# A change to a kernel

A Trainium2 kernel in raw Bass. Each change is traced through the code before it is run; then its result is given, and at the end why.

## The inputs

From the reference program:

~~~python
kernel_name = 'mk_gnn_preln_d1_gnn_r8_5e6148'
~~~

The reference program's inputs, by name, type and shape:

~~~text
x: float32 [12500, 32]
src: int32 [400000]
dst: int32 [400000]
edge_attr_16: float32 [400000, 16]
edge_type_8: int32 [400000]
node_type_4: int32 [12500]
L0_gnn_hetero_w: float32 [4, 32, 32]
L0_gnn_hetero_b: float32 [4, 32]
L0_gnn_edge_type_emb: float32 [8, 16]
L0_gnn_edge_attr_w: float32 [16, 16]
L0_gnn_att_w: float32 [96, 1]
L0_gnn_lin_w: float32 [48, 32]
~~~

## The kernel

This version passes the check below. Parts that the changes do not touch are left out, as marked.

~~~python
import concourse.bass as bass
from concourse import mybir
from contextlib import ExitStack
N_NODES = 12500
N_EDGES = 400000
F_IN = 32
F_EDGE = 16
N_NODE_TYPES = 4
N_EDGE_TYPES = 8
SLOPE = 0.2
P = 128
EPP = N_EDGES // P
NPP = -(-N_NODES // P)
N_PAD = P * NPP
T = 25
CHUNKS = EPP // T
U = 5
ITERS = CHUNKS // U
BLOCK = 5
BPC = T // BLOCK
N_BLOCKS = N_EDGES // BLOCK
NO_ROWS = 10
DIGITS = (98, 4, 4, 8, 8)
DIGIT_AT = (0, 98, 102, 106, 114)
KD = sum(DIGITS)
LO = 128
PICK_T = 4
PICKS = -(-T // PICK_T)
TS = (4, 3, 4, 3, 4)
TS_BEFORE = (0, 4, 7, 11, 14)
TS_ITER = sum(TS)
TSM = max(TS)
SEL = CHUNKS * TSM
G = 5
TG = T // G
YW = F_IN + 2
NG = 7
GN = NPP // NG
VW = F_IN + 1
RW = F_IN + 3
META = 2 * T + 1
BIG = 3.0e38
OUT_OF = -float(2 ** 126)
ROUND = 12582912.0
N7 = 7
NODE_ITERS = NPP // N7
WARM_UP = 14
MB = N7 * N_NODE_TYPES
def gnn_kernel(nc, x, meta, dst_rows, dst_tmajor, type_tmajor, sel_src, row_edges, row_last, edge_attr_t, node_type,
               hetero_wT, hetero_bT, edge_type_emb, edge_attr_w, att_w, lin_w, out):
    fp32, bf16, i32 = mybir.dt.float32, mybir.dt.bfloat16, mybir.dt.int32
    ALU, ACT, AX = mybir.AluOpType, mybir.ActivationFunctionType, mybir.AxisListType
    ds = bass.ds
    table_dram = nc.dram_tensor("table_dram", (N_PAD, YW), fp32, kind="Internal").ap()
    digit_dram = nc.dram_tensor("digit_dram", (len(DIGITS), CHUNKS, T * P), bf16, kind="Internal").ap()
    score_dram = nc.dram_tensor("score_dram", (N_PAD,), fp32, kind="Internal").ap()
    sel_code_dram = nc.dram_tensor("sel_code_dram", (CHUNKS, TSM * P), mybir.dt.float16, kind="Internal").ap()
    rows_dram = nc.dram_tensor("rows_dram", (N_EDGES + N_PAD * BLOCK, RW), fp32, kind="Internal").ap()
    rows_pm = rows_dram[0:N_EDGES, :].rearrange("(p e) f -> p e f", p=P)
    rows_after = rows_dram[1:N_EDGES + 1, :].rearrange("(p e) f -> p e f", p=P)
# ... lines 61 to 63 left out
    with ctx:
        def sb(name, shape, dt=fp32):
            return ctx.enter_context(nc.sbuf_tensor(name, shape, dt))
        def sem(name):
            return ctx.enter_context(nc.semaphore(name))
        ident = sb("ident", [P, P])
        part = sb("part", [P, 1])
        free98 = sb("free98", [P, NPP])
        free128 = sb("free128", [P, P])
        half128 = sb("half128", [P, P])
        node_id = sb("node_id", [P, NPP])
        part_group = sb("part_group", [P, NG])
        group_row = sb("group_row", [MB, N7])
        group_sel = sb("group_sel", [MB, N7])
        types8 = sb("types8", [P, N_EDGE_TYPES])
# ... lines 79 to 88 left out
        emb_act = sb("emb_act", [P, N_EDGE_TYPES, F_EDGE])
        att_type = sb("att_type", [P, F_EDGE])
        type_score = sb("type_score", [P, N_EDGE_TYPES])
        parts = sb("parts", [P, 3, NG, VW * GN], bf16)
        x_sb = parts[:].rearrange("p k g m -> p (k g m)").bitcast(fp32)[:, 0:NPP * F_IN].rearrange(
            "p (n f) -> p n f", f=F_IN)
        h = sb("h", [P, NPP, F_IN])
        node_buf = sb("node_buf", [P, NPP * RW])
        table = node_buf[:, 0:NPP * YW].rearrange("p (n f) -> p n f", f=YW)
        def in_node_buf(at, shape, parts=P):
            size = shape[0] * shape[1]
            return node_buf[0:parts, at:at + size].rearrange("p (a b) -> p a b", b=shape[1])
        stat = sb("stat", [P, 4, NPP])
        ntype = sb("ntype", [P, NPP], i32)
        ntype_f = sb("ntype_f", [P, NPP])
        tmask = sb("tmask", [P, NPP, N_NODE_TYPES])
        hm = [sb(f"hm{k}", [P, N7, P]) for k in range(2)]
        hmask = [sb(f"hmask{k}", [P, MB]) for k in range(2)]
        hmT = [sb(f"hmT{k}", [P, N7 * P]) for k in range(2)]
        maskT = [sb(f"maskT{k}", [MB, P]) for k in range(2)]
        s_node = sb("s_node", [P, NPP])
        s_full = sb("s_full", [P, LO])
# ... lines 111 to 119 left out
        dst_f = sb("dst_f", [P, EPP])
        hi_f = sb("hi_f", [P, EPP])
# ... lines 122 to 126 left out
        rows = [sb(f"rows{u}", [P, T, RW]) for u in range(U)]
# ... lines 128 to 147 left out
        sums = sb("sums", [P, VW, T + 1])
        sel_code = sb("sel_code", [P, SEL], mybir.dt.float16)
        sel_node = sb("sel_node", [P, SEL])
        code_sb = [dst_f[:, (NG + u) * (TSM * P // 2):(NG + u + 1) * (TSM * P // 2)].bitcast(mybir.dt.float16)
                   for u in range(U)]
        sel_onehot = dst_f[:, 0:NG * TSM * P // 2].bitcast(bf16).rearrange("p (g e) -> p g e", g=NG)
        sel_mask = sb("sel_mask", [P, TSM, GN])
        sel_prod = h[:].rearrange("p n f -> p (n f)")[:, T * NPP:T * NPP + VW * GN].rearrange("p (f n) -> p f n", n=GN)
        table_group = [table[:, g * GN:(g + 1) * GN, 0:VW].rearrange("p n f -> p f n") for g in range(NG)]
        part_rest = [b[:].rearrange("p a b -> p (a b)")[:, 0:VW * GN].rearrange("p (f n) -> p f n", n=GN)
                     for b in (*rows, *hm)]
        def part_of(k, g):
            return parts[:, k, g, :].rearrange("p (f n) -> p f n", n=GN)
        last_in_buf = [(buf.rearrange("p (n j f) -> p n j f", j=BLOCK, f=RW), n) for buf, n in (
            *((b[:].bitcast(fp32)[:, 0:9 * BLOCK * RW], 9) for b in hib_sb),
            (dst_f[:, 0:17 * BLOCK * RW], 17), (hi_f[:, 0:17 * BLOCK * RW], 17),
            (node_buf[:, 0:19 * BLOCK * RW], 19))][::-1]
        last_at = [sum(n for _, n in last_in_buf[0:k]) for k in range(len(last_in_buf) + 1)]
        is_node = hm[0][:].rearrange("p a b -> p (a b)")[:, 0:NPP * (BLOCK + 1)].rearrange("p (n j) -> p n j", j=BLOCK + 1)
        is_last = hm[1][:].rearrange("p a b -> p (a b)")[:, 0:NPP * BLOCK].rearrange("p (n j) -> p n j", j=BLOCK)
        no_rows = gath[0][:].rearrange("p a b -> p (a b)")[:, 0:NO_ROWS * RW].rearrange("p (n f) -> p n f", f=RW)
        sel_tmp = [h[:].rearrange("p n f -> p (n f)")[:, k * 2 * SEL:(k + 1) * 2 * SEL] for k in range(3)]
        differ = sb("differ", [P, P], bf16)
        sign_sums = sb("sign_sums", [P, NPP])
        sign_parts = sb("sign_parts", [P, 3, NPP], bf16)
# ... lines 173 to 188 left out
        scale = sb("scale", [P, 2, NPP])
# ... lines 190 to 197 left out
        def bank(name, n=1):
            return ctx.enter_context(nc.psum_tensor(name, [P, n, 512], fp32))
# ... lines 200 to 203 left out
        ps_sel = ps_misc
# ... lines 205 to 212 left out
        dve_step = sem("dve_step")
# ... lines 214 to 231 left out
        tab_sb = sem("tab_sb")
        table_out = sem("table_out")
# ... lines 234 to 241 left out
        codes_ready = sem("codes_ready")
        codes_out = sem("codes_out")
        code_in = [sem(f"code_in{u}") for u in range(U)]
        sel_first_ready = sem("sel_first_ready")
        sel_onehot_ready = sem("sel_onehot_ready")
        part_copied = sem("part_copied")
        rest_ready = sem("rest_ready")
        parts_ready = sem("parts_ready")
        sel_mm = sem("sel_mm")
        sel_read = sem("sel_read")
        gather_turns = sem("gather_turns")
# ... lines 253 to 255 left out
        gathered = [sem(f"gathered{u}") for u in range(U)]
# ... lines 257 to 305 left out
        out_done = sem("out_done")
        def count(n):
            return n + 1
        def selected(i, u):
            return i * TS_ITER + TS_BEFORE[u]
        def start_at_one(eng, *sems):
            for s in sems:
                eng.sem_inc(s, 1)
        def is_unsorted(eng):
            eng.wait_ge(unsorted_ready, 1)
            return eng.value_load(unsorted_i[0:1, 0:1], min_val=0, max_val=1)
        block = ctx.enter_context(nc.Block())
        @block.sync
        def _(sp):
            def load_hib(c, u):
                for k, (n, at) in enumerate(zip(DIGITS, DIGIT_AT)):
                    sp.dma_start(hib_sb[u][at:at + n, :], digit_dram[k, ds(c, 1), :].rearrange("a e -> (a e)")
                                 .partition_broadcast(n)).then_inc(hib_in[u], 16)
            def load_code(c, u):
                sp.dma_start(code_sb[u], sel_code_dram[ds(c, 1), :].rearrange("a e -> (a e)")
                             .partition_broadcast(P)).then_inc(code_in[u], 16)
            def load_attr(c, u):
                sp.dma_start(attr_sb[u][:], edge_attr_t[:, ds(c, 1), :].rearrange("k a m -> k (a m)")).then_inc(
                    attr_in[u], 16)
# ... lines 330 to 382 left out
            for u in range(U):
                sp.wait_ge(stored[u], 16 * ITERS + 1)
            flag = is_unsorted(sp)
            sp.wait_ge(sel_mm, count(ITERS * TS_ITER))
            sp.dma_start(x_sb, x).then_inc(x_in, 16)
            with sp.If(flag < 1):
                sp.dma_start(tails[:], rows_pm[:, EPP - 1, :]).then_inc(tails_in, 16)
# ... lines 390 to 405 left out
        def _(pool):
# ... lines 407 to 412 left out
            for tile, base, step, mult in ((part, 0, 0, 1), (free98, 0, 1, 0), (free128, 0, 1, 0),
                                           (node_id, 0, 1, NPP), (types8, 0, 1, 0),
                                           (group_row, 0, -N_NODE_TYPES, 1),
                                           (part_group, 0, P, 1)):
                nc.gpsimd.iota(tile[:], [[step, tile.shape[1]]], base=base, channel_multiplier=mult,
                               allow_small_or_imprecise_dtypes=True).then_inc(consts, 1)
            for k, pattern in enumerate(([[1, 4], [0, 32]], [[0, 4], [1, 4], [0, 8]], [[0, 16], [1, 8]])):
# ... lines 420 to 423 left out
            with pool.Fori(0, ITERS) as i:
                for u in range(U):
                    pool.wait_ge(meta_in[u], (i + 1) * 16)
                    pool.sem_inc(gather_turns, 1)
                    for t in range(T - TS[u]):
                        nc.gpsimd.indirect_dma_start(
                            gath[u][:, t, :], None, table_dram,
                            bass.IndirectOffsetOnAxis(ap=meta_sb[u][:, t:t + 1], axis=0)).then_inc(gathered[u], 16)
            for u in range(U):
                pool.wait_ge(stored[u], 16 * ITERS + 1)
            flag = is_unsorted(pool)
            with pool.If(flag < 1):
# ... lines 436 to 466 left out
        def _(act):
# ... lines 468 to 477 left out
            with act.Fori(0, NODE_ITERS // 2) as i:
                for k in range(2):
# ... lines 480 to 482 left out
                    for b, w in enumerate((4 * P, 3 * P)):
                        last = nc.scalar.copy(hmT[k][:, b * 4 * P:b * 4 * P + w], ps_hmT[k][:, b, 0:w])
                    last.then_inc(hmT_sb, 1)
            act.wait_ge(tab_sb, NODE_ITERS + 2)
            for g in range(NG):
                nc.scalar.copy(part_of(0, g), table_group[g]).then_inc(part_copied, 1)
            for g in range(NG):
                act.wait_ge(rest_ready, g + 1)
                nc.scalar.copy(part_of(1, g), part_rest[g]).then_inc(part_copied, 1)
            for g in range(NG):
                act.wait_ge(rest_ready, NG + g + 1)
                last = nc.scalar.copy(part_of(2, g), part_rest[g])
            last.then_inc(parts_ready, 1)
            act.wait_ge(parts_ready, 1)
            act.wait_ge(head_counted, 1)
            act.wait_ge(table_out, 16)
            def scale_attr(c):
                act.wait_ge(attr_mm, c + 1)
                act.wait_ge(eae_ready, count(c))
                nc.scalar.mul(eae_s, ps_attr[0:G * F_EDGE, :, 0:TG * P // 2], SLOPE).then_inc(eae_scaled, 1)
            def chunk(i, u, final):
                c = i * U + u
                act.wait_ge(places_ready, c + 1)
                act.wait_ge(signs_mm, count(c))
                for t in range(BPC):
                    nc.scalar.activation(sign_hi[:, t, :], half128[:], ACT.Sign, bias=hic[u][:, t:t + 1],
                                         scale=-1.0)
                    last = nc.scalar.activation(sign_lo[:, t, :], half128[:, 0:NPP], ACT.Sign,
                                                bias=loc[u][:, t:t + 1], scale=-1.0)
                last.then_inc(signs_ready, 1)
                act.wait_ge(args_ready, c + 1)
                nc.scalar.activation(wts[:], args[:], ACT.Exp).then_inc(exp_done, 1)
                act.wait_ge(stored[u], i * 16 + 1)
                nc.scalar.copy(rows[u][:, :, VW], mrun[:, 1:T + 1])
                nc.scalar.copy(rows[u][:, :, VW + 1], dstc[u][:, 1:T + 1])
                act.wait_ge(exp_done, c + 1)
                act.wait_ge(sums_ready, count(c))
                nc.scalar.copy(keep[:, :, 1:T + 1], wts[:, 1:2, :].broadcast_to([P, VW, T])).then_inc(
                    keep_ready, 1)
                if not final:
                    scale_attr(c + 1)
                act.wait_ge(sums_ready, count(c + 1))
                nc.scalar.copy(rows[u][:, :, 0:VW], sums[:, :, 1:T + 1].rearrange("p f t -> p t f")).then_inc(
                    rows_sums, 1)
                act.wait_ge(rows_sums, count(c + 1))
                act.dma_start(rows_pm[:, ds(c * T, T), :], rows[u][:]).then_inc(stored[u], 16)
            scale_attr(0)
            with act.Fori(0, ITERS - 1) as i:
                for u in range(U):
                    chunk(i, u, False)
            for u in range(U):
                chunk(ITERS - 1, u, u == U - 1)
            flag = is_unsorted(act)
            with act.If(flag < 1):
                act.wait_ge(targs_ready, 1)
# ... lines 538 to 545 left out
        def _(pe):
# ... lines 547 to 556 left out
            def transposes(n, k):
                pe.wait_ge(hm_ready, n + 1)
                if not isinstance(n, int) or n:
                    pe.wait_ge(hmT_sb, n)
                    pe.wait_ge(maskT_sb, n)
                nc.tensor.transpose(ps_msg[0:MB, k, 0:P], hmask[k][:], ident[:])
                for j in range(N7):
                    last = nc.tensor.transpose(ps_hmT[k][:, j // 4, j % 4 * P:(j % 4 + 1) * P], hm[k][:, j, :],
                                               ident[:])
                last.then_inc(hmT_mm, 1)
            def products(n, k):
                pe.wait_ge(hmT_sb, count(n + 1))
                pe.wait_ge(maskT_sb, count(n + 1))
                pe.wait_ge(tab_sb, n + 1)
                nc.tensor.matmul(ps_misc[:, k, 0:N7 * YW], maskT[k][:], node_b7[:].rearrange("p a b -> p (a b)"),
                                 start=True, stop=False)
                for j in range(N7):
                    last = nc.tensor.matmul(ps_misc[:, k, j * YW:(j + 1) * YW], hmT[k][:, j * P:(j + 1) * P],
                                            node_w[:], start=False, stop=(j == N7 - 1))
                last.then_inc(tab_mm, 1)
# ... lines 577 to 590 left out
            pe.wait_ge(falls_ready, 1)
            nc.tensor.matmul(ps_misc[:, 0, 0:1], before_me[:], falls[:, 0:1], start=True, stop=True).then_inc(
                falls_mm, 1)
            pe.wait_ge(s_parts, 1)
            pe.wait_ge(diag_in, 3 * G * 16)
            def select(i, u, j):
                pe.wait_ge(sel_onehot_ready if j else sel_first_ready, i * U + u + 1)
                pe.wait_ge(sel_read, count(selected(i, u) + (j - 1 if j > 1 else 0)))
                for g in range(NG):
                    for k in range(3):
                        last = nc.tensor.matmul(ps_sel[:, j % 2, 0:VW * GN], sel_onehot[:, g, j * P:(j + 1) * P],
                                                parts[:, k, g, :], start=(g == 0 and k == 0),
                                                stop=(g == NG - 1 and k == 2))
                last.then_inc(sel_mm, 1)
            def dst_scores(c, g):
                pe.wait_ge(onehot_ready, c + 1)
                pe.wait_ge(picked, count(c * PICKS + (g - 1 if g else 0)))
                for t in range(g * PICK_T, min(T, (g + 1) * PICK_T)):
                    j = t - g * PICK_T
                    for k in range(3):
                        last = nc.tensor.matmul(ps_pick[:, g % 2, j * LO:(j + 1) * LO],
                                                onehot[0:KD, t * P:(t + 1) * P], s_dst[0:KD, k, :],
                                                start=(k == 0), stop=(k == 2))
                last.then_inc(pick_mm, 1)
            def attr_product(i, u):
                pe.wait_ge(attr_in[u], (i + 1) * 16)
                for b in range(2):
                    last = nc.tensor.matmul(ps_attr[0:G * F_EDGE, b, 0:TG * P // 2], attr_w[:],
                                            attr_sb[u][:, b * (TG * P // 2):(b + 1) * (TG * P // 2)],
                                            start=True, stop=True)
                last.then_inc(attr_mm, 1)
            def chunk(i, u, final):
                c = i * U + u
                after = (i if u < U - 1 else i + 1, (u + 1) % U)
                dst_scores(c, 0)
                dst_scores(c, 1)
                if not final:
                    select(*after, 0)
                dst_scores(c, 2)
                dst_scores(c, 3)
                pe.wait_ge(eae_ready, count(c + 1))
                if not final:
                    attr_product(*after)
                pe.wait_ge(msg_added, count(c))
                pe.wait_ge(signs_summed, count(c + 1))
                eae_flat = eae.rearrange("k a b -> k (a b)")
                for g in range(TG):
                    last = nc.tensor.matmul(ps_msg[:, g // 3, g % 3 * G * VW:(g % 3 + 1) * G * VW],
                                            eae_flat[:, g * P:(g + 1) * P], msg_w[:], start=True, stop=True)
                last.then_inc(msg_mm, 1)
                for g in range(4, PICKS):
                    dst_scores(c, g)
                if not final:
                    select(*after, 1)
                    select(*after, 2)
                pe.wait_ge(signs_ready, c + 1)
                pe.wait_ge(msg_added, count(c + 1))
                for t in range(BPC):
                    last = nc.tensor.matmul(ps_signs, sign_hi[:, t, :], sign_lo[:, t, :], start=(t == 0),
                                            stop=(t == BPC - 1))
                last.then_inc(signs_mm, 1)
                if not final:
                    for j in range(3, TS[after[1]]):
                        select(*after, j)
            attr_product(0, 0)
            pe.wait_ge(parts_ready, 1)
            for j in range(TS[0]):
                select(0, 0, j)
            with pe.Fori(0, ITERS - 1) as i:
                for u in range(U):
                    chunk(i, u, False)
            for u in range(U):
                chunk(ITERS - 1, u, u == U - 1)
            pe.wait_ge(sign_parts_ready, 1)
            for k in range(3):
                last = nc.tensor.matmul(ps_misc[:, 1, 0:NPP], differ[:], sign_parts[:, k, :], start=(k == 0),
                                        stop=(k == 2))
            last.then_inc(differ_mm, 1)
            flag = is_unsorted(pe)
            with pe.If(flag < 1):
# ... lines 671 to 689 left out
        def _(dve):
# ... lines 691 to 694 left out
            def done(ins, at=0):
                steps[0] += 1
                ins.then_inc(dve_step, 1)
                dve.wait_ge(dve_step, at + steps[0])
            def step(ins):
                steps[0] += 1
                ins.then_inc(dve_step, 1)
                return steps[0]
            def need(k, at):
                dve.wait_ge(dve_step, at + k)
            def stage(own_steps):
                taken = [0]
                def stage_done(ins, at=0):
                    taken[0] += 1
                    ins.then_inc(own_steps, 1)
                    dve.wait_ge(own_steps, at + taken[0])
                return stage_done
            def dst_first(u):
                return dstc[u][:, 1:T + 1].rearrange("p (a b) -> p a b", b=BLOCK)[:, :, 0]
# ... lines 714 to 727 left out
                                           ALU.add).then_inc(places_ready, 1)
            v.memset(keep[:, :, 0:1], 0.0)
            v.memset(sums[:], 0.0).then_inc(zeros_ready, 1)
            v.memset(sign_sums[:], 0.0)
            v.memset(no_rows[:, :, 0:VW], 0.0)
            v.memset(no_rows[:, :, VW:VW + 1], -BIG)
            v.memset(no_rows[:, :, VW + 1:RW], -1.0).then_inc(node_rows_ready, 1)
# ... lines 735 to 760 left out
            v.tensor_tensor(node_b7[:], node_b[:].unsqueeze(1).broadcast_to([MB, N7, YW]),
                            group_sel[:].unsqueeze(2).broadcast_to([MB, N7, YW]), ALU.mult).then_inc(node_b7_ready, 1)
            def by_type(n, k):
                v.tensor_tensor(hm[k][:].rearrange("p n (k f) -> p n k f", f=F_IN),
                                h[:, ds(n * N7, N7), :].unsqueeze(2).broadcast_to([P, N7, N_NODE_TYPES, F_IN]),
                                tmask[:, ds(n * N7, N7), :].unsqueeze(3).broadcast_to([P, N7, N_NODE_TYPES, F_IN]),
                                ALU.mult)
                v.tensor_copy(hmask[k][:].rearrange("p (n k) -> p n k", k=N_NODE_TYPES),
                              tmask[:, ds(n * N7, N7), :]).then_inc(hm_ready, 1)
            def from_psum(n, k):
                dve.wait_ge(hmT_mm, n + 1)
                dve.wait_ge(tab_mm, n + 1)
                v.tensor_copy(maskT[k][:], ps_msg[0:MB, k, 0:P]).then_inc(maskT_sb, 1)
            def table_rows(n, k):
                dve.wait_ge(tab_mm, n + 3)
                v.tensor_scalar(table[:, ds(n * N7, N7), :],
                                ps_misc[:, k, 0:N7 * YW].rearrange("p (n f) -> p n f", f=YW), 1.0, None,
                                ALU.mult).then_inc(tab_sb, 1)
# ... lines 779 to 789 left out
            def div98(to, src):
                done(v.tensor_scalar(to, src, 1.0 / NPP, 0.5 / NPP - 0.5, ALU.mult, ALU.add))
                done(v.tensor_scalar(to, to, ROUND, ROUND, ALU.add, ALU.subtract))
            table_rows(NODE_ITERS - 2, 0)
            table_rows(NODE_ITERS - 1, 1)
            dve.wait_ge(tab_sb, NODE_ITERS + 2)
            done(v.memset(s_full[:], 0.0))
            v.tensor_copy(s_node[:], table[:, :, F_IN + 1]).then_inc(s_node_ready, 1)
            for g in range(NG):
                dve.wait_ge(part_copied, g + 1)
                v.tensor_tensor(part_rest[g], table_group[g], part_of(0, g), ALU.subtract).then_inc(rest_ready, 1)
            for g in range(NG):
                dve.wait_ge(part_copied, NG + g + 1)
                v.tensor_tensor(part_rest[g], part_rest[g], part_of(1, g), ALU.subtract).then_inc(rest_ready, 1)
            dve.wait_ge(dst_in, 32)
            dve.wait_ge(table_out, 16)
            for k, (shift, mask) in enumerate(((7, 127), (5, 3), (3, 3), (0, 7))):
# ... lines 807 to 884 left out
            done(v.tensor_copy(head_idx[:, 1:2], head[:, 5:6]))
            done(v.tensor_scalar(contrib[:], free128[:], part[:, 0:1], None, ALU.is_lt))
            done(v.scalar_tensor_tensor(contrib[:], rlast[:], redge[:, 0:1], contrib[:], ALU.is_equal, ALU.mult))
            def select_onehots(u, tiles, ready):
                for g in range(NG):
                    last = v.tensor_scalar(sel_onehot[:, g, tiles], code_sb[u][:, tiles], part_group[:, g:g + 1],
                                           None, ALU.is_equal)
                last.then_inc(ready, 1)
            def select_first(i, u):
                c = i * U + u
                dve.wait_ge(code_in[u], (i + 1) * 16)
                if not isinstance(c, int) or c:
                    dve.wait_ge(sel_mm, count(selected(i, u) - TS[u - 1] + 1))
                select_onehots(u, slice(0, P), sel_first_ready)
            def select_others(i, u):
                c = i * U + u
                dve.wait_ge(sel_mm, count(selected(i, u)))
                select_onehots(u, slice(P, TS[u] * P), sel_onehot_ready)
                return step(v.tensor_tensor(sel_mask[:], sel_node[:, ds(c * TSM, TSM)].unsqueeze(2).broadcast_to(
                    [P, TSM, GN]), free98[:, 0:GN].unsqueeze(1).broadcast_to([P, TSM, GN]), ALU.is_equal))
            def take_product(i, u, j):
                dve.wait_ge(sel_mm, count(selected(i, u) + j + 1))
                v.tensor_tensor(sel_prod, ps_sel[:, j % 2, 0:VW * GN].rearrange("p (f n) -> p f n", n=GN),
                                sel_mask[:, j:j + 1, :].broadcast_to([P, VW, GN]), ALU.mult).then_inc(sel_read, 1)
            def take_sum(i, u, j):
                dve.wait_ge(sel_read, count(selected(i, u) + j + 1))
                return step(v.tensor_reduce(gath[u][:, T - 1 - j, 0:VW], sel_prod, AX.X, ALU.add))
            def picks(c, g):
                dve.wait_ge(pick_mm, count(c * PICKS + g + 1))
                tiles = slice(g * PICK_T, min(T, (g + 1) * PICK_T))
                n = tiles.stop - tiles.start
                v.tensor_reduce(dscore[:, tiles], ps_pick[:, g % 2, 0:n * LO].rearrange("p (t m) -> p t m", m=LO),
                                AX.X, ALU.max).then_inc(picked, 1)
            def sum_signs(c):
                dve.wait_ge(signs_mm, count(c))
                dve.wait_ge(signs_summed, count(c))
                v.tensor_tensor(sign_sums[:], sign_sums[:], ps_signs, ALU.add).then_inc(signs_summed, 1)
            def dst_onehot(i, u):
                dve.wait_ge(hib_in[u], (i + 1) * 16 * len(DIGITS))
                v.tensor_scalar(onehot[0:KD, :], hib_sb[u][0:KD, :], row_code[0:KD, :], None, ALU.is_equal).then_inc(
                    onehot_ready, 1)
            def chunk(i, u, at, final):
# ... lines 927 to 934 left out
                dve.wait_ge(eae_scaled, c + 1)
                dve.wait_ge(msg_mm, count(c))
                v.tensor_tensor(eae, eae_s, ps_attr[0:G * F_EDGE, :, 0:TG * P // 2], ALU.max).then_inc(
                    eae_ready, 1)
                if not final:
                    k_sel = select_others(*after)
                    need(k_sel, at)
                    take_product(*after, 0)
                picks(c, 2)
                if not final:
                    take_sum(*after, 0)
                    if not isinstance(i, int) or c + 2 < CHUNKS:
                        select_first(i if u < U - 2 else i + 1, (u + 2) % U)
                for g in range(3, PICKS):
                    picks(c, g)
                if not final:
                    dst_onehot(*after)
                dve.wait_ge(gathered[u], (i + 1) * (16 * (T - TS[u])))
                dve.wait_ge(msg_mm, count(c + 1))
                v.tensor_tensor(msg[:, 0:3 * G, :], gath[u][:, 0:3 * G, 0:VW],
                                ps_msg[:, 0, 0:3 * G * VW].rearrange("p (t f) -> p t f", f=VW), ALU.add)
# ... lines 956 to 998 left out
                                     terms.rearrange("p f t -> p (f t)"), 0.0, ALU.mult,
                                     ALU.add).then_inc(sums_ready, 1)
                if not final:
                    for j in range(3, TS[after[1]]):
                        need(k_take, at)
                        take_product(*after, j)
                        k_take = take_sum(*after, j)
            dve.wait_ge(table_out, 16)
            select_first(0, 0)
            need(select_others(0, 0), 0)
            dst_onehot(0, 0)
            for j in range(TS[0]):
                take_product(0, 0, j)
                need(take_sum(0, 0, j), 0)
            select_first(0, 1)
            before = steps[0]
            STEPS = U * 12 + TS_ITER
            with dve.Fori(0, ITERS - 1) as i:
                for u in range(U):
                    chunk(i, u, i * STEPS, False)
# ... lines 1019 to 1060 left out
            with dve.If(flag >= 1):
# ... lines 1062 to 1064 left out
                STEPS = 14
# ... lines 1066 to 1125 left out
def kernel(x, src, dst, edge_attr_16, edge_type_8, node_type_4, L0_gnn_hetero_w, L0_gnn_hetero_b,
# ... lines 1127 to 1130 left out
    x, src, dst = np.asarray(x), np.asarray(src), np.asarray(dst)
    node_type, edge_type = np.asarray(node_type_4), np.asarray(edge_type_8)
    pad = N_PAD - N_NODES
    rows = dst.reshape(P, EPP)
    before = np.full((P, 1), -1, dst.dtype)
# ... lines 1136 to 1139 left out
    row_edges = np.stack([rows[:, 0], rows[:, -1], np.concatenate([none, rows[:-1, -1]]),
                          np.concatenate([rows[1:, 0], none])], axis=1)
    attr = np.asarray(edge_attr_16).reshape(P, CHUNKS, TG, G, F_EDGE).transpose(3, 4, 1, 2, 0)
    sel = src.reshape(P, CHUNKS, T)[:, :, :T - 1 - TSM:-1]
    arrays = {
        "x_in": np.concatenate([x, np.zeros((pad, F_IN), x.dtype)]).reshape(P, NPP, F_IN),
        "meta_in": meta,
# ... lines 1147 to 1163 left out
    for name in list(arrays):
        arrays[name] = np.ascontiguousarray(arrays[name])
        args.append(nc.dram_tensor(name, arrays[name].shape, mybir.dt.from_np(arrays[name].dtype),
                                   kind="ExternalInput").ap())
    out = nc.dram_tensor("out_dram", (P, NPP, F_IN), mybir.dt.float32, kind="ExternalOutput").ap()
# ... lines 1169 to 1172 left out
~~~

## The check

Each version is built for the chip and then run in the instruction-level simulator with its race detector on. The run must end, and the outputs must be finite and agree with the reference within bounds. A version can fail by a data race, a semaphore race, a deadlock, NaN or inf, wrong values, a read of memory that it has not written, or a refusal by the build. The simulator fills memory that was never written with NaN and refuses most reads of bytes that still belong to an earlier tile.

## Change 1, to the kernel above

~~~diff
--- before.py
+++ after.py
@@ -26,11 +26,8 @@
 LO = 128
 PICK_T = 4
 PICKS = -(-T // PICK_T)
-TS = (4, 3, 4, 3, 4)
-TS_BEFORE = (0, 4, 7, 11, 14)
-TS_ITER = sum(TS)
-TSM = max(TS)
-SEL = CHUNKS * TSM
+TS = 5
+SEL = CHUNKS * TS
 G = 5
 TG = T // G
 YW = F_IN + 2
@@ -54,7 +51,7 @@
     table_dram = nc.dram_tensor("table_dram", (N_PAD, YW), fp32, kind="Internal").ap()
     digit_dram = nc.dram_tensor("digit_dram", (len(DIGITS), CHUNKS, T * P), bf16, kind="Internal").ap()
     score_dram = nc.dram_tensor("score_dram", (N_PAD,), fp32, kind="Internal").ap()
-    sel_code_dram = nc.dram_tensor("sel_code_dram", (CHUNKS, TSM * P), mybir.dt.float16, kind="Internal").ap()
+    sel_code_dram = nc.dram_tensor("sel_code_dram", (CHUNKS, TS * P), mybir.dt.float16, kind="Internal").ap()
     rows_dram = nc.dram_tensor("rows_dram", (N_EDGES + N_PAD * BLOCK, RW), fp32, kind="Internal").ap()
     rows_pm = rows_dram[0:N_EDGES, :].rearrange("(p e) f -> p e f", p=P)
     rows_after = rows_dram[1:N_EDGES + 1, :].rearrange("(p e) f -> p e f", p=P)
@@ -72,7 +69,8 @@
         free128 = sb("free128", [P, P])
         half128 = sb("half128", [P, P])
         node_id = sb("node_id", [P, NPP])
-        part_group = sb("part_group", [P, NG])
+        minus_group = sb("minus_group", [P, NG])
+        one = sb("one", [P, 1])
         group_row = sb("group_row", [MB, N7])
         group_sel = sb("group_sel", [MB, N7])
         types8 = sb("types8", [P, N_EDGE_TYPES])
@@ -89,9 +87,8 @@
         emb_act = sb("emb_act", [P, N_EDGE_TYPES, F_EDGE])
         att_type = sb("att_type", [P, F_EDGE])
         type_score = sb("type_score", [P, N_EDGE_TYPES])
-        parts = sb("parts", [P, 3, NG, VW * GN], bf16)
-        x_sb = parts[:].rearrange("p k g m -> p (k g m)").bitcast(fp32)[:, 0:NPP * F_IN].rearrange(
-            "p (n f) -> p n f", f=F_IN)
+        sel_table = sb("sel_table", [P, NG, VW * GN])
+        x_sb = sel_table[:].rearrange("p g m -> p (g m)")[:, 0:NPP * F_IN].rearrange("p (n f) -> p n f", f=F_IN)
         h = sb("h", [P, NPP, F_IN])
         node_buf = sb("node_buf", [P, NPP * RW])
         table = node_buf[:, 0:NPP * YW].rearrange("p (n f) -> p n f", f=YW)
@@ -102,9 +99,10 @@
         ntype = sb("ntype", [P, NPP], i32)
         ntype_f = sb("ntype_f", [P, NPP])
         tmask = sb("tmask", [P, NPP, N_NODE_TYPES])
-        hm = [sb(f"hm{k}", [P, N7, P]) for k in range(2)]
+        hm_all = sb("hm_all", [P, 4 * N7 * P])
+        hm = [hm_all[:, k * N7 * P:(k + 1) * N7 * P].rearrange("p (n m) -> p n m", m=P) for k in range(2)]
         hmask = [sb(f"hmask{k}", [P, MB]) for k in range(2)]
-        hmT = [sb(f"hmT{k}", [P, N7 * P]) for k in range(2)]
+        hmT = [hm_all[:, (2 + k) * N7 * P:(3 + k) * N7 * P] for k in range(2)]
         maskT = [sb(f"maskT{k}", [MB, P]) for k in range(2)]
         s_node = sb("s_node", [P, NPP])
         s_full = sb("s_full", [P, LO])
@@ -148,25 +146,27 @@
         sums = sb("sums", [P, VW, T + 1])
         sel_code = sb("sel_code", [P, SEL], mybir.dt.float16)
         sel_node = sb("sel_node", [P, SEL])
-        code_sb = [dst_f[:, (NG + u) * (TSM * P // 2):(NG + u + 1) * (TSM * P // 2)].bitcast(mybir.dt.float16)
-                   for u in range(U)]
-        sel_onehot = dst_f[:, 0:NG * TSM * P // 2].bitcast(bf16).rearrange("p (g e) -> p g e", g=NG)
-        sel_mask = sb("sel_mask", [P, TSM, GN])
-        sel_prod = h[:].rearrange("p n f -> p (n f)")[:, T * NPP:T * NPP + VW * GN].rearrange("p (f n) -> p f n", n=GN)
+        code_sb = [dst_f[:, u * (TS * P // 2):(u + 1) * (TS * P // 2)].bitcast(mybir.dt.float16) for u in range(U)]
+        SW = TS * P
+        h_flat = h[:].rearrange("p n f -> p (n f)")
+        SIGN_W = BPC * (P + NPP) // 2
+        sel_parts = [[(0, 5, hm_all[:, 0:5 * SW]), (5, NG, dst_f[:, U * SW // 2:U * SW // 2 + 2 * SW])],
+                     [(0, 4, h_flat[:, 0:4 * SW]), (4, NG, hi_f[:, SIGN_W:SIGN_W + 3 * SW])]]
+        def sel_onehot(k, g):
+            g0, _, words = sel_parts[k][0] if g < sel_parts[k][0][1] else sel_parts[k][1]
+            return words[:, (g - g0) * SW:(g - g0 + 1) * SW]
+        sel_mask = sb("sel_mask", [P, TS, GN])
+        sel_prod = h_flat[:, 4 * SW:4 * SW + VW * GN].rearrange("p (f n) -> p f n", n=GN)
         table_group = [table[:, g * GN:(g + 1) * GN, 0:VW].rearrange("p n f -> p f n") for g in range(NG)]
-        part_rest = [b[:].rearrange("p a b -> p (a b)")[:, 0:VW * GN].rearrange("p (f n) -> p f n", n=GN)
-                     for b in (*rows, *hm)]
-        def part_of(k, g):
-            return parts[:, k, g, :].rearrange("p (f n) -> p f n", n=GN)
         last_in_buf = [(buf.rearrange("p (n j f) -> p n j f", j=BLOCK, f=RW), n) for buf, n in (
             *((b[:].bitcast(fp32)[:, 0:9 * BLOCK * RW], 9) for b in hib_sb),
             (dst_f[:, 0:17 * BLOCK * RW], 17), (hi_f[:, 0:17 * BLOCK * RW], 17),
             (node_buf[:, 0:19 * BLOCK * RW], 19))][::-1]
         last_at = [sum(n for _, n in last_in_buf[0:k]) for k in range(len(last_in_buf) + 1)]
-        is_node = hm[0][:].rearrange("p a b -> p (a b)")[:, 0:NPP * (BLOCK + 1)].rearrange("p (n j) -> p n j", j=BLOCK + 1)
-        is_last = hm[1][:].rearrange("p a b -> p (a b)")[:, 0:NPP * BLOCK].rearrange("p (n j) -> p n j", j=BLOCK)
+        is_node = hm[0].rearrange("p a b -> p (a b)")[:, 0:NPP * (BLOCK + 1)].rearrange("p (n j) -> p n j", j=BLOCK + 1)
+        is_last = hm[1].rearrange("p a b -> p (a b)")[:, 0:NPP * BLOCK].rearrange("p (n j) -> p n j", j=BLOCK)
         no_rows = gath[0][:].rearrange("p a b -> p (a b)")[:, 0:NO_ROWS * RW].rearrange("p (n f) -> p n f", f=RW)
-        sel_tmp = [h[:].rearrange("p n f -> p (n f)")[:, k * 2 * SEL:(k + 1) * 2 * SEL] for k in range(3)]
+        sel_tmp = [hm_all[:, 0:2 * SEL], hm_all[:, 2 * SEL:4 * SEL], h_flat[:, 0:2 * SEL]]
         differ = sb("differ", [P, P], bf16)
         sign_sums = sb("sign_sums", [P, NPP])
         sign_parts = sb("sign_parts", [P, 3, NPP], bf16)
@@ -242,11 +242,10 @@
         codes_ready = sem("codes_ready")
         codes_out = sem("codes_out")
         code_in = [sem(f"code_in{u}") for u in range(U)]
-        sel_first_ready = sem("sel_first_ready")
+        one_ready = sem("one_ready")
+        sel_dist_ready = sem("sel_dist_ready")
         sel_onehot_ready = sem("sel_onehot_ready")
-        part_copied = sem("part_copied")
-        rest_ready = sem("rest_ready")
-        parts_ready = sem("parts_ready")
+        sel_table_ready = sem("sel_table_ready")
         sel_mm = sem("sel_mm")
         sel_read = sem("sel_read")
         gather_turns = sem("gather_turns")
@@ -307,7 +306,7 @@
         def count(n):
             return n + 1
         def selected(i, u):
-            return i * TS_ITER + TS_BEFORE[u]
+            return (i * U + u) * TS
         def start_at_one(eng, *sems):
             for s in sems:
                 eng.sem_inc(s, 1)
@@ -383,7 +382,7 @@
             for u in range(U):
                 sp.wait_ge(stored[u], 16 * ITERS + 1)
             flag = is_unsorted(sp)
-            sp.wait_ge(sel_mm, count(ITERS * TS_ITER))
+            sp.wait_ge(sel_mm, count(CHUNKS * TS))
             sp.dma_start(x_sb, x).then_inc(x_in, 16)
             with sp.If(flag < 1):
                 sp.dma_start(tails[:], rows_pm[:, EPP - 1, :]).then_inc(tails_in, 16)
@@ -413,7 +412,7 @@
             for tile, base, step, mult in ((part, 0, 0, 1), (free98, 0, 1, 0), (free128, 0, 1, 0),
                                            (node_id, 0, 1, NPP), (types8, 0, 1, 0),
                                            (group_row, 0, -N_NODE_TYPES, 1),
-                                           (part_group, 0, P, 1)):
+                                           (minus_group, 0, -P, -1)):
                 nc.gpsimd.iota(tile[:], [[step, tile.shape[1]]], base=base, channel_multiplier=mult,
                                allow_small_or_imprecise_dtypes=True).then_inc(consts, 1)
             for k, pattern in enumerate(([[1, 4], [0, 32]], [[0, 4], [1, 4], [0, 8]], [[0, 16], [1, 8]])):
@@ -425,7 +424,7 @@
                 for u in range(U):
                     pool.wait_ge(meta_in[u], (i + 1) * 16)
                     pool.sem_inc(gather_turns, 1)
-                    for t in range(T - TS[u]):
+                    for t in range(T - TS):
                         nc.gpsimd.indirect_dma_start(
                             gath[u][:, t, :], None, table_dram,
                             bass.IndirectOffsetOnAxis(ap=meta_sb[u][:, t:t + 1], axis=0)).then_inc(gathered[u], 16)
@@ -485,22 +484,29 @@
                     last.then_inc(hmT_sb, 1)
             act.wait_ge(tab_sb, NODE_ITERS + 2)
             for g in range(NG):
-                nc.scalar.copy(part_of(0, g), table_group[g]).then_inc(part_copied, 1)
-            for g in range(NG):
-                act.wait_ge(rest_ready, g + 1)
-                nc.scalar.copy(part_of(1, g), part_rest[g]).then_inc(part_copied, 1)
-            for g in range(NG):
-                act.wait_ge(rest_ready, NG + g + 1)
-                last = nc.scalar.copy(part_of(2, g), part_rest[g])
-            last.then_inc(parts_ready, 1)
-            act.wait_ge(parts_ready, 1)
+                last = nc.scalar.copy(sel_table[:, g, :].rearrange("p (f n) -> p f n", n=GN), table_group[g])
+            last.then_inc(sel_table_ready, 1)
+            act.wait_ge(sel_table_ready, 1)
             act.wait_ge(head_counted, 1)
             act.wait_ge(table_out, 16)
             def scale_attr(c):
                 act.wait_ge(attr_mm, c + 1)
                 act.wait_ge(eae_ready, count(c))
                 nc.scalar.mul(eae_s, ps_attr[0:G * F_EDGE, :, 0:TG * P // 2], SLOPE).then_inc(eae_scaled, 1)
-            def chunk(i, u, final):
+            def select_onehots(i, u, k):
+                c = i * U + u
+                act.wait_ge(code_in[u], (i + 1) * 16)
+                if not isinstance(c, int) or c > 1:
+                    act.wait_ge(sel_mm, count((c - 1) * TS))
+                for g in range(NG):
+                    last = nc.scalar.activation(sel_onehot(k, g), code_sb[u], ACT.Abs,
+                                                bias=minus_group[:, g:g + 1])
+                last.then_inc(sel_dist_ready, 1)
+                act.wait_ge(sel_dist_ready, c + 1)
+                for _, _, near in sel_parts[k]:
+                    last = nc.scalar.activation(near, near, ACT.Relu, bias=one[:, 0:1], scale=-1.0)
+                last.then_inc(sel_onehot_ready, 1)
+            def chunk(i, u, k, final):
                 c = i * U + u
                 act.wait_ge(places_ready, c + 1)
                 act.wait_ge(signs_mm, count(c))
@@ -510,6 +516,8 @@
                     last = nc.scalar.activation(sign_lo[:, t, :], half128[:, 0:NPP], ACT.Sign,
                                                 bias=loc[u][:, t:t + 1], scale=-1.0)
                 last.then_inc(signs_ready, 1)
+                if not isinstance(c, int) or c + 2 < CHUNKS:
+                    select_onehots(i if u < U - 2 else i + 1, (u + 2) % U, k)
                 act.wait_ge(args_ready, c + 1)
                 nc.scalar.activation(wts[:], args[:], ACT.Exp).then_inc(exp_done, 1)
                 act.wait_ge(stored[u], i * 16 + 1)
@@ -527,11 +535,15 @@
                 act.wait_ge(rows_sums, count(c + 1))
                 act.dma_start(rows_pm[:, ds(c * T, T), :], rows[u][:]).then_inc(stored[u], 16)
             scale_attr(0)
-            with act.Fori(0, ITERS - 1) as i:
-                for u in range(U):
-                    chunk(i, u, False)
+            act.wait_ge(one_ready, 1)
+            select_onehots(0, 0, 0)
+            select_onehots(0, 1, 1)
+            with act.Fori(0, (ITERS - 1) // 2) as i:
+                for odd in range(2):
+                    for u in range(U):
+                        chunk(i * 2 + odd, u, (odd + u) % 2, False)
             for u in range(U):
-                chunk(ITERS - 1, u, u == U - 1)
+                chunk(ITERS - 1, u, u % 2, u == U - 1)
             flag = is_unsorted(act)
             with act.If(flag < 1):
                 act.wait_ge(targs_ready, 1)
@@ -593,14 +605,13 @@
                 falls_mm, 1)
             pe.wait_ge(s_parts, 1)
             pe.wait_ge(diag_in, 3 * G * 16)
-            def select(i, u, j):
-                pe.wait_ge(sel_onehot_ready if j else sel_first_ready, i * U + u + 1)
+            def select(i, u, j, k):
+                pe.wait_ge(sel_onehot_ready, i * U + u + 1)
                 pe.wait_ge(sel_read, count(selected(i, u) + (j - 1 if j > 1 else 0)))
                 for g in range(NG):
-                    for k in range(3):
-                        last = nc.tensor.matmul(ps_sel[:, j % 2, 0:VW * GN], sel_onehot[:, g, j * P:(j + 1) * P],
-                                                parts[:, k, g, :], start=(g == 0 and k == 0),
-                                                stop=(g == NG - 1 and k == 2))
+                    last = nc.tensor.matmul(ps_sel[:, j % 2, 0:VW * GN],
+                                            sel_onehot(k, g)[:, j * P:(j + 1) * P], sel_table[:, g, :],
+                                            start=(g == 0), stop=(g == NG - 1))
                 last.then_inc(sel_mm, 1)
             def dst_scores(c, g):
                 pe.wait_ge(onehot_ready, c + 1)
@@ -619,13 +630,13 @@
                                             attr_sb[u][:, b * (TG * P // 2):(b + 1) * (TG * P // 2)],
                                             start=True, stop=True)
                 last.then_inc(attr_mm, 1)
-            def chunk(i, u, final):
+            def chunk(i, u, k, final):
                 c = i * U + u
                 after = (i if u < U - 1 else i + 1, (u + 1) % U)
                 dst_scores(c, 0)
                 dst_scores(c, 1)
                 if not final:
-                    select(*after, 0)
+                    select(*after, 0, 1 - k)
                 dst_scores(c, 2)
                 dst_scores(c, 3)
                 pe.wait_ge(eae_ready, count(c + 1))
@@ -641,8 +652,8 @@
                 for g in range(4, PICKS):
                     dst_scores(c, g)
                 if not final:
-                    select(*after, 1)
-                    select(*after, 2)
+                    select(*after, 1, 1 - k)
+                    select(*after, 2, 1 - k)
                 pe.wait_ge(signs_ready, c + 1)
                 pe.wait_ge(msg_added, count(c + 1))
                 for t in range(BPC):
@@ -650,17 +661,18 @@
                                             stop=(t == BPC - 1))
                 last.then_inc(signs_mm, 1)
                 if not final:
-                    for j in range(3, TS[after[1]]):
-                        select(*after, j)
+                    for j in range(3, TS):
+                        select(*after, j, 1 - k)
             attr_product(0, 0)
-            pe.wait_ge(parts_ready, 1)
-            for j in range(TS[0]):
-                select(0, 0, j)
-            with pe.Fori(0, ITERS - 1) as i:
-                for u in range(U):
-                    chunk(i, u, False)
+            pe.wait_ge(sel_table_ready, 1)
+            for j in range(TS):
+                select(0, 0, j, 0)
+            with pe.Fori(0, (ITERS - 1) // 2) as i:
+                for odd in range(2):
+                    for u in range(U):
+                        chunk(i * 2 + odd, u, (odd + u) % 2, False)
             for u in range(U):
-                chunk(ITERS - 1, u, u == U - 1)
+                chunk(ITERS - 1, u, u % 2, u == U - 1)
             pe.wait_ge(sign_parts_ready, 1)
             for k in range(3):
                 last = nc.tensor.matmul(ps_misc[:, 1, 0:NPP], differ[:], sign_parts[:, k, :], start=(k == 0),
@@ -728,6 +740,7 @@
                                            ALU.add).then_inc(places_ready, 1)
             v.memset(keep[:, :, 0:1], 0.0)
             v.memset(sums[:], 0.0).then_inc(zeros_ready, 1)
+            v.memset(one[:], 1.0).then_inc(one_ready, 1)
             v.memset(sign_sums[:], 0.0)
             v.memset(no_rows[:, :, 0:VW], 0.0)
             v.memset(no_rows[:, :, VW:VW + 1], -BIG)
@@ -761,7 +774,7 @@
             v.tensor_tensor(node_b7[:], node_b[:].unsqueeze(1).broadcast_to([MB, N7, YW]),
                             group_sel[:].unsqueeze(2).broadcast_to([MB, N7, YW]), ALU.mult).then_inc(node_b7_ready, 1)
             def by_type(n, k):
-                v.tensor_tensor(hm[k][:].rearrange("p n (k f) -> p n k f", f=F_IN),
+                v.tensor_tensor(hm[k].rearrange("p n (k f) -> p n k f", f=F_IN),
                                 h[:, ds(n * N7, N7), :].unsqueeze(2).broadcast_to([P, N7, N_NODE_TYPES, F_IN]),
                                 tmask[:, ds(n * N7, N7), :].unsqueeze(3).broadcast_to([P, N7, N_NODE_TYPES, F_IN]),
                                 ALU.mult)
@@ -795,12 +808,7 @@
             dve.wait_ge(tab_sb, NODE_ITERS + 2)
             done(v.memset(s_full[:], 0.0))
             v.tensor_copy(s_node[:], table[:, :, F_IN + 1]).then_inc(s_node_ready, 1)
-            for g in range(NG):
-                dve.wait_ge(part_copied, g + 1)
-                v.tensor_tensor(part_rest[g], table_group[g], part_of(0, g), ALU.subtract).then_inc(rest_ready, 1)
-            for g in range(NG):
-                dve.wait_ge(part_copied, NG + g + 1)
-                v.tensor_tensor(part_rest[g], part_rest[g], part_of(1, g), ALU.subtract).then_inc(rest_ready, 1)
+            dve.wait_ge(sel_table_ready, 1)
             dve.wait_ge(dst_in, 32)
             dve.wait_ge(table_out, 16)
             for k, (shift, mask) in enumerate(((7, 127), (5, 3), (3, 3), (0, 7))):
@@ -885,23 +893,10 @@
             done(v.tensor_copy(head_idx[:, 1:2], head[:, 5:6]))
             done(v.tensor_scalar(contrib[:], free128[:], part[:, 0:1], None, ALU.is_lt))
             done(v.scalar_tensor_tensor(contrib[:], rlast[:], redge[:, 0:1], contrib[:], ALU.is_equal, ALU.mult))
-            def select_onehots(u, tiles, ready):
-                for g in range(NG):
-                    last = v.tensor_scalar(sel_onehot[:, g, tiles], code_sb[u][:, tiles], part_group[:, g:g + 1],
-                                           None, ALU.is_equal)
-                last.then_inc(ready, 1)
-            def select_first(i, u):
+            def select_mask(i, u):
                 c = i * U + u
-                dve.wait_ge(code_in[u], (i + 1) * 16)
-                if not isinstance(c, int) or c:
-                    dve.wait_ge(sel_mm, count(selected(i, u) - TS[u - 1] + 1))
-                select_onehots(u, slice(0, P), sel_first_ready)
-            def select_others(i, u):
-                c = i * U + u
-                dve.wait_ge(sel_mm, count(selected(i, u)))
-                select_onehots(u, slice(P, TS[u] * P), sel_onehot_ready)
-                return step(v.tensor_tensor(sel_mask[:], sel_node[:, ds(c * TSM, TSM)].unsqueeze(2).broadcast_to(
-                    [P, TSM, GN]), free98[:, 0:GN].unsqueeze(1).broadcast_to([P, TSM, GN]), ALU.is_equal))
+                return step(v.tensor_tensor(sel_mask[:], sel_node[:, ds(c * TS, TS)].unsqueeze(2).broadcast_to(
+                    [P, TS, GN]), free98[:, 0:GN].unsqueeze(1).broadcast_to([P, TS, GN]), ALU.is_equal))
             def take_product(i, u, j):
                 dve.wait_ge(sel_mm, count(selected(i, u) + j + 1))
                 v.tensor_tensor(sel_prod, ps_sel[:, j % 2, 0:VW * GN].rearrange("p (f n) -> p f n", n=GN),
@@ -937,19 +932,17 @@
                 v.tensor_tensor(eae, eae_s, ps_attr[0:G * F_EDGE, :, 0:TG * P // 2], ALU.max).then_inc(
                     eae_ready, 1)
                 if not final:
-                    k_sel = select_others(*after)
+                    k_sel = select_mask(*after)
                     need(k_sel, at)
                     take_product(*after, 0)
                 picks(c, 2)
                 if not final:
                     take_sum(*after, 0)
-                    if not isinstance(i, int) or c + 2 < CHUNKS:
-                        select_first(i if u < U - 2 else i + 1, (u + 2) % U)
                 for g in range(3, PICKS):
                     picks(c, g)
                 if not final:
                     dst_onehot(*after)
-                dve.wait_ge(gathered[u], (i + 1) * (16 * (T - TS[u])))
+                dve.wait_ge(gathered[u], (i + 1) * (16 * (T - TS)))
                 dve.wait_ge(msg_mm, count(c + 1))
                 v.tensor_tensor(msg[:, 0:3 * G, :], gath[u][:, 0:3 * G, 0:VW],
                                 ps_msg[:, 0, 0:3 * G * VW].rearrange("p (t f) -> p t f", f=VW), ALU.add)
@@ -999,20 +992,18 @@
                                      terms.rearrange("p f t -> p (f t)"), 0.0, ALU.mult,
                                      ALU.add).then_inc(sums_ready, 1)
                 if not final:
-                    for j in range(3, TS[after[1]]):
+                    for j in range(3, TS):
                         need(k_take, at)
                         take_product(*after, j)
                         k_take = take_sum(*after, j)
             dve.wait_ge(table_out, 16)
-            select_first(0, 0)
-            need(select_others(0, 0), 0)
+            need(select_mask(0, 0), 0)
             dst_onehot(0, 0)
-            for j in range(TS[0]):
+            for j in range(TS):
                 take_product(0, 0, j)
                 need(take_sum(0, 0, j), 0)
-            select_first(0, 1)
             before = steps[0]
-            STEPS = U * 12 + TS_ITER
+            STEPS = U * (12 + TS)
             with dve.Fori(0, ITERS - 1) as i:
                 for u in range(U):
                     chunk(i, u, i * STEPS, False)
@@ -1140,7 +1131,7 @@
     row_edges = np.stack([rows[:, 0], rows[:, -1], np.concatenate([none, rows[:-1, -1]]),
                           np.concatenate([rows[1:, 0], none])], axis=1)
     attr = np.asarray(edge_attr_16).reshape(P, CHUNKS, TG, G, F_EDGE).transpose(3, 4, 1, 2, 0)
-    sel = src.reshape(P, CHUNKS, T)[:, :, :T - 1 - TSM:-1]
+    sel = src.reshape(P, CHUNKS, T)[:, :, :T - 1 - TS:-1]
     arrays = {
         "x_in": np.concatenate([x, np.zeros((pad, F_IN), x.dtype)]).reshape(P, NPP, F_IN),
         "meta_in": meta,
~~~

### Trace

1. Hunks in order.
- Constants: `TS = 5`, `SEL = CHUNKS * TS` = 625; the per-slot tuples, `TSM` and `TS_ITER` go.
- `sel_code_dram` becomes (125, 640).
- `part_group` becomes `minus_group`; `one` [P, 1] is new.
- `parts` (three bf16 pieces) becomes fp32 `sel_table`; `x_sb` aliases it.
- `hm` and `hmT` become slices of `hm_all`.
- `code_sb`, the one-hots, `sel_prod` and `sel_tmp` get new places in `dst_f`, `hm_all`, `h` and `hi_f`; `part_rest` goes.
- Semaphores: `sel_first_ready`, `part_copied`, `rest_ready` and `parts_ready` go; `one_ready`, `sel_dist_ready` and `sel_table_ready` come.
- SP: final `sel_mm` count. Pool: iota values and 20 gathers per chunk.
- ACT: copies the table, builds one-hots with Abs then Relu, two buffers, loop of 12 double trips.
- PE: one fp32 matmul per group, buffer chosen by parity, the same double loop.
- DVE: `one` memset, no split of the table, no one-hots, `select_mask`, five takes.
- Host: `sel` takes the last five tiles.

2. Extents, in fp32 words per partition. SW = 640. `hm_all` has 4·7·128 = 3584; buffer 0 uses 0:3200. `dst_f` has 3125; codes use 0:1600 and groups 5 and 6 use 1600:2880. `h` has 98·32 = 3136; buffer 1 uses 0:2560 and `sel_prod` 2560:3022. `hi_f` has 3125; SIGN_W = 5·226/2 = 565 and groups 4 to 6 use 565:2485. `sel_tmp` uses 0:1250 and 1250:2500 of `hm_all` and 0:1250 of `h`. All lie in bounds and apart from each other in the main loop.

3. Space: `parts` was 3·7·462·2 = 19404 bytes and `sel_table` is 7·462·4 = 12936. `sel_code` grows 250 bytes, `sel_node` 500, `sel_mask` 56, `one` 4. The net change is a fall. `x_sb` needs 3136 words of 3234.

4. Does the arithmetic give a one-hot? The iota gives -128g - p. Abs of code + bias is the integer distance; Relu of 1 - distance is 1 at distance 0 and 0 otherwise. Codes up to 895 are exact in fp16, and arithmetic on ACT is fp32 by the Trainium skill's ScalarE page. The operands of Abs are [P, 640] inputs and [P, 1] fp32 biases in SBUF, which is legal. `near` is rewritten in place over an identical pattern. Between Abs and Relu stands `act.wait_ge(sel_dist_ready, c + 1)`, so the same-engine read waits for completion. The counts are 1, 2, then c+1, one per call.

5. Does every bias have its writer? `one` has `v.memset(one[:], 1.0).then_inc(one_ready, 1)` and ACT waits `one_ready`. `minus_group` still counts into `consts`, and ACT is behind `tab_sb` from DVE. The line in which DVE waits for `consts` is left out; the number of iotas did not change.

6. Buffer reuse on ACT. Chunk c builds c' = c + 2 in buffer k = c % 2. The wait is `sel_mm` at count((c' - 1)·5). First trip: c = 0, c' = 2, wait 6, which is all five selects of chunk 0, the earlier user of buffer 0. Middle: c = 60, c' = 62, wait 306 = 1 + 61·5, selects through chunk 60. Last: c = 122, c' = 124, wait 616, through chunk 122. Each is exactly the previous user of that buffer. The prologue's c = 0 and 1 skip the wait rightly.

7. Parity. The loop trip 2i + odd gives c = 5(2i + odd) + u, parity odd + u, as passed. ITERS - 1 = 24 is even, so 12 double trips cover chunks 0 to 119; trip 24 has parity u. PE reads chunk c + 1 with 1 - k. The prologue uses 0 for (0,0) and 1 for (0,1). In the tail, u = 0, 1, 2 build 122, 123, 124 and `c + 2 < CHUNKS` stops the rest. PE's `sel_onehot_ready` at c + 1 is met once per chunk.

8. Deadlock? In the start, PE issues `attr_product(0, 0)` before it waits on one-hots, so ACT's `scale_attr(0)` finishes, then ACT builds 0 and 1. DVE's `take_product(0, 0, j)` waits on PE, which needs ACT and, from j = 2 on, DVE's earlier products. In steady state ACT at chunk c waits for chunk c's selects, which PE issues at the end of its chunk c - 1. Those need DVE's products 0 to 2 of chunk c, taken in its chunk c - 1 before it waits for ACT's `keep`, and ACT's signs of chunk c - 1, already issued. PE's select of c + 1 needs one-hots built in ACT chunk c - 1. No cycle shows.

9. PSUM: `ps_sel[:, j % 2, 0:462]` is 1848 bytes in one bank. For j = 4 PE waits `sel_read` at count(base + 3), products 0 to 2; bank 0 was last read by product 2. For j = 3, base + 2, product 1 of bank 1. For the next chunk's j = 0 the wait is all five products. Start is on g = 0 only and stop on g = 6, so the sum is sound.

10. DVE steps: `select_mask` is one step, as `select_others` was; five takes replace 3 or 4, so a chunk has 12 + 5 and STEPS = 85. In the added j = 4 pass `need(k_take, at)` precedes `take_product`, so `sel_prod` is not overwritten early. `gath[u]` column T-1-4 = 20 is the first one Pool no longer gathers; 20 gathers give 320 per trip, as the wait says. `no_rows` uses the first 350 words of `gath[0]`, below column 20.

11. Old tenants of the new places. `hm` and `hmT` end with the last products, and `table_rows(NODE_ITERS - 1, 1)` waits `tab_mm` before DVE goes on to `sel_tmp`. `node_buf` must not be reused before the table is copied: DVE waits `sel_table_ready` and `table_out`. `x_sb` reloads after `sel_mm` 626, after all reads of `sel_table`. ACT writes `hm_all`, `h`, `hi_f` and `dst_f` in its prologue behind `code_in`, `head_counted` and `table_out`; the codes come out of `sel_tmp`. Whether DVE still reads `sel_tmp` (for `sel_node`) or `hi_f` after `codes_ready` stands in left-out lines, as does what else sits in `h` and where the signs sit. SIGN_W is exactly the size of the two sign arrays, which suits their being at the front of `hi_f`.

12. Is `code_sb` refilled too early? The SP wait is left out. `sel_onehot_ready` now follows ACT's Abs reads, and `sel_mm` follows it, so either one still covers the reader.

13. Precision: the one-hot times fp32 `sel_table` now goes through one fp32 matmul per group in place of three bf16 pieces; the products and `hmT` transposes already use fp32 operands on PE. The sum has one nonzero term.

14. Weighing: no printed line fails. The riskiest new access is ACT's early write of buffer 1 into `h` and `hi_f`, ordered by `act.wait_ge(code_in[u], (i + 1) * 16)` and `head_counted` in the prologue, and by the `sel_mm` wait in the loop. A race with left-out DVE reads in the prologue is the remaining doubt. The forecast is a pass.

Verdict before the run: it passes the check (chance of passing: 77 in 100).

### Result

The version passed the check. It also gave the right result on a Trainium2 chip.

## Why change 1 passed

A near version failed with a data race:

~~~text
RaceCondition: Single-core race (core 0)
WRITE(node_buf) without proper synchronization with prior op READ(node_buf) which is Activation instruction #33, but this WRITE is only synchronized with Activation instructions through #32.
Prior Instruction I-1162 : ACT TensorCopy wait:S[tab_sb]>=16 out=[dt.float32@sel_table_set:[[3234, 128], [1, 462]]] in=[dt.float32@node_buf_set:[[3430, 128], [1, 33], [34, 14]]] 
[cut]
~~~

From that version to this one:

~~~diff
--- before.py
+++ after.py
@@ -809,4 +809,5 @@
             done(v.memset(s_full[:], 0.0))
             v.tensor_copy(s_node[:], table[:, :, F_IN + 1]).then_inc(s_node_ready, 1)
+            dve.wait_ge(sel_table_ready, 1)
             dve.wait_ge(dst_in, 32)
             dve.wait_ge(table_out, 16)
~~~

The removed split of the table carried an ordering with it. In the old code DVE waited on `part_copied` for every group before it subtracted, so ACT's first reads of `table_group[g]` were finished before DVE went on. The change deletes that loop, while ACT still reads `node_buf` in `last = nc.scalar.copy(sel_table[:, g, :]...`, now seven copies with one increment on the last.

The line that keeps the order is `dve.wait_ge(sel_table_ready, 1)`, placed before `dve.wait_ge(dst_in, 32)`. ACT's increment sits on the seventh copy, which reads the last group of `table`, nodes 84 to 97 of each partition; ACT's queue is strict FIFO by the Trainium skill, so its completion covers the earlier six.

The near version lacks only that wait. Its message names the pair's first side: ACT instruction I-1162, waiting `tab_sb`>=16, reading `node_buf` with 14 nodes of stride 34 into `sel_table`, and a later WRITE to `node_buf` synchronized with Activation only through #32. The writing instruction is cut from the message; it is likely DVE scratch placed in `node_buf`, in left-out lines. `table_out` does not help: it covers the DMA's read of the table, not ACT's. The rule, that another engine's read must be waited for before the bytes are rewritten, comes from the message and the skill's account of unsynchronized engines.

The trace in hindsight. The forecast was right. Step 11 decided the matter: "DVE waits `sel_table_ready` and `table_out`" names the ordering whose absence made the near version race, although it takes one sentence. Step 14 then ranks a different access as riskiest, ACT's early write into `h` and `hi_f`. 

Recounted: 306 and 616 in step 6, STEPS = 85 and 320 in step 10, 626 in step 11. Steps 5, 11 and 12 rested on left-out lines. The passing run closes the doubts about DVE reads of `sel_tmp` and `hi_f`, and about the refill of `code_sb`, for the checker; the chip gave the right result too.

To carry over. When a change removes a block of work, list the waits removed with it, and check that any engine still reading the shared buffer is waited for before another engine rewrites it.
